# A change to a kernel

A Trainium2 kernel in raw Bass. Each change is traced through the code before it is run; then its result is given, and at the end why.

## The inputs

The reference program's inputs, by name, type and shape:

~~~text
x: float32 [1, 2048, 256]
ctx_1024: float32 [1, 1601, 256]
mask_1x1xSxS2_ik0: int32 [1, 1, 2048, 1601]
L0_attn_Wq: float32 [256, 256]
L0_attn_Wk: float32 [256, 256]
L0_attn_Wv: float32 [256, 256]
L0_attn_q_gamma: float32 [16]
L0_attn_q_beta: float32 [16]
L0_attn_k_gamma: float32 [16]
L0_attn_k_beta: float32 [16]
L0_attn_Wo: float32 [256, 256]
L0_attn_bo: float32 [256]
L0_xattn_Wq: float32 [256, 256]
L0_xattn_bq: float32 [256]
L0_xattn_Wk: float32 [256, 256]
L0_xattn_bk: float32 [256]
L0_xattn_Wv: float32 [256, 256]
L0_xattn_bv: float32 [256]
L0_xattn_Wo: float32 [256, 256]
L0_xattn_bo: float32 [256]
L0_ffn_weight: float32 [256, 256]
L0_ffn_bias: float32 [256]
L1_attn_w_attn: float32 [768, 256]
L1_attn_b_attn: float32 [768]
L1_attn_w_proj: float32 [256, 256]
L1_attn_b_proj: float32 [256]
L1_attn_w_fc: float32 [1024, 256]
L1_attn_b_fc: float32 [1024]
L1_attn_w_mlp_proj: float32 [256, 1024]
L1_attn_b_mlp_proj: float32 [256]
L1_xattn_q_w: float32 [256, 256]
L1_xattn_q_b: float32 [256]
L1_xattn_k_w: float32 [256, 256]
L1_xattn_k_b: float32 [256]
L1_xattn_v_w: float32 [256, 256]
L1_xattn_v_b: float32 [256]
L1_xattn_o_w: float32 [256, 256]
L1_xattn_o_b: float32 [256]
L1_ffn_gate_w: float32 [8, 256]
L1_ffn_gate_bias: float32 [8]
L1_ffn_w1: float32 [8, 512, 256]
L1_ffn_w2: float32 [8, 256, 512]
L1_ffn_w3: float32 [8, 512, 256]
L1_ffn_sw1: float32 [512, 256]
L1_ffn_sw2: float32 [256, 512]
L1_ffn_sw3: float32 [512, 256]
~~~

## The kernel

This version passes the check below. Parts that the changes do not touch are left out, as marked.

~~~python
from contextlib import ExitStack, contextmanager
import numpy as np
import concourse.bass as bass
from concourse import mybir
F32 = mybir.dt.float32
BF16 = mybir.dt.bfloat16
F32R = mybir.dt.float32r
I32 = mybir.dt.int32
I16 = mybir.dt.int16
FP8 = mybir.dt.float8e4
ALU = mybir.AluOpType
ACT = mybir.ActivationFunctionType
AX = mybir.AxisListType.X
RMAX = bass.bass_isa.ReduceOp.max
P = 128
S = 2048
S2 = 1601
D = 256
H = 16
HD = D // H
NT = S // P
NT2 = -(-S2 // P)
NC = D // P
CH = 512
HALF = S // 2
SUB = HALF // 4
PARTS = [0, 1, 2, 0, 1, 0], [0, 0, 0, 1, 1, 2]
KQ = HD * 6
# ... lines 29 to 34 left out
FIRST_SEMAPHORE, PHASE_SEMAPHORES = 160, 30
PHASES_SO_FAR = {}
def tiles(n, w):
    return [(a, min(w, n - a)) for a in range(0, n, w)]
@contextmanager
def phase(nc):
    number = nc.next_id()
    turns = PHASES_SO_FAR[id(nc)] = PHASES_SO_FAR.get(id(nc), 0) + 1
    first = FIRST_SEMAPHORE + PHASE_SEMAPHORES * (turns % 2)
    sems = []
    def sem(name):
        assert len(sems) < PHASE_SEMAPHORES
        sems.append(nc.alloc_semaphore(name=f"{name}_{number}", num=first + len(sems)))
        return sems[-1]
# ... lines 49 to 53 left out
    def __init__(self, eng, sem, start=0):
        self.eng, self.sem, self.n = eng, sem, start
# ... lines 56 to 59 left out
def load_phase(nc, e):
    with phase(nc) as sem:
        loaded = sem("loaded")
        with nc.Block() as block:
            @block.sync
            def _(sp):
                pairs = [(e.ident, e.d["ident"])]
                pairs += [(e.wide[:, i * P:(i + 1) * P], e.d[n]) for i, n in enumerate(("masked", "upper", "lower"))]
                pairs += [(e.x_nat, e.d["x"].rearrange("(t p) c -> p t c", p=P)),
                          (e.xT, e.d["xT"].rearrange("(k p) t -> p k t", p=P))]
                for dst, src in pairs:
                    sp.dma_start(dst, src).then_inc(loaded, 16)
                sp.wait_ge(loaded, 16 * len(pairs))
            @block.vector
            def _(dve):
# ... lines 75 to 80 left out
                nc.vector.tensor_copy(e.ident16, e.ident)
                for i, dst in enumerate((e.big16, e.upper16, e.lower16)):
                    nc.vector.tensor_copy(dst, e.wide[:, i * P:(i + 1) * P])
def transpose_phase(nc, e, src, dst):
    with phase(nc) as sem:
        turned = sem("turned")
        with nc.Block() as block:
            groups = [(c, g) for g in range(NT // 4) for c in range(NC)]
            @block.tensor
            def _(pe):
                for b, (c, g) in enumerate(groups):
                    for i in range(4):
                        last = nc.tensor.transpose(e.ps[:, b, i * P:(i + 1) * P],
                                                   src[:, 4 * g + i, c * P:(c + 1) * P], e.ident)
                    last.then_inc(turned, 1)
            @block.vector
            def _(dve):
                for b, (c, g) in enumerate(groups):
                    if b % 2 == 0:
                        dve.wait_ge(turned, b + 1)
                        nc.vector.tensor_copy(dst[:, c, g * CH:(g + 1) * CH], e.ps[:, b, :])
            @block.scalar
            def _(act):
                for b, (c, g) in enumerate(groups):
# ... lines 105 to 129 stand in the diff
            def _(pe):
                if loads:
                    pe.wait_ge(loaded, 16 * len(loads))
                for i, (w, bias, scale, src, dst, o, a, n) in enumerate(work):
                    if i >= 8:
                        pe.wait_ge(whole, i - 7)
                    if w is None:
                        for t in range(n // P):
                            last = nc.tensor.transpose(e.ps[:, i % 8, t * P:(t + 1) * P],
                                                       src[:, a // P + t, o * P:(o + 1) * P], e.ident)
                    else:
                        for c in range(NC):
                            last = nc.tensor.matmul(e.ps[:, i % 8, 0:n], w[:, c, o * P:(o + 1) * P],
                                                    src[:, c, a:a + n], start=(c == 0), stop=(c == NC - 1))
                    last.then_inc(made, 1)
            @block.vector
            def _(dve):
                if loads:
                    dve.wait_ge(loaded, 16 * len(loads))
                def take(i):
                    w, bias, scale, src, dst, o, a, n = work[i]
# ... lines 151 to 154 left out
                    if bias is None:
                        nc.vector.tensor_scalar(full, e.ps[:, i % 8, 0:n], scale, None, ALU.mult).then_inc(whole, 1)
                    else:
                        nc.vector.tensor_scalar(full, e.ps[:, i % 8, 0:n], bias[:, o:o + 1], scale,
                                                ALU.add, ALU.mult).then_inc(whole, 1)
# ... lines 160 to 171 left out
            def _(act):
                def cut(i, part, src, count, done):
                    n = work[i][-1]
                    act.wait_ge(count, i + 1)
                    nc.scalar.activation(e.parts[i % SLOTS][:, part, 0:n], src[i % SLOTS][:, 0:n], ACT.Copy).then_inc(done, 1)
# ... lines 177 to 184 left out
            def _(pool):
                for i, (w, bias, scale, src, dst, o, a, n) in enumerate(work):
# ... lines 187 to 189 left out
def attention_phase(nc, e, keys, causal, masked, value, masks_ahead=False):
    steps = []
    for half in range(2):
        for t, (a, n) in enumerate(tiles(keys, P)):
            first = max(0, a - half * HALF) if causal else 0
            if first < HALF:
                steps.append((half, t, first, n))
    ns = len(steps)
    half_end = [max(i for i, s in enumerate(steps) if s[0] == half) for half in range(2)]
    units = []
    for t in range(NT):
        if causal:
            pieces = tiles((t + 1) * P, CH)
        else:
            pieces = tiles(keys, -(-keys // -(-keys // CH)))
        units += [(t, i, a, w) for i, (a, w) in enumerate(pieces)]
    nu = len(units)
    assert nu % 2 == 0
    pieces_max = max(u[1] for u in units) + 1
    n_units = nu + 1
    p_slots = 4
    lead = (0.34 if causal else 0.2 if not masked else 0.16) * sum(HALF - s[2] for s in steps)
    width = [HALF - s[2] for s in steps]
    turn = max(i for i in range(ns) if sum(width[i + 1:ns - 2]) >= lead)
# ... lines 214 to 216 left out
    for n, i in enumerate(order):
        upto = nu * sum(width[j] for j in order[:n + 1]) // sum(width[j] for j in order)
# ... lines 219 to 223 left out
    with phase(nc) as sem:
        sp_waited = sem("sp_waited")
        stacks_in = sem("stacks_in")
        max_out, max_in = sem("max_out"), sem("max_in")
        unit_ready, unit_used, unit_seen = sem("unit_ready"), sem("unit_used"), sem("unit_seen")
        s_ready, exp_done, pv_done = sem("s_ready"), sem("exp_done"), sem("pv_done")
        v_ready = sem("v_ready")
# ... lines 231 to 244 stand in the diff
            def heads(eng, body):
                body(0, (0, 1, 2), False, True, True)
                body(1, (1, 2, 0), True, True, True)
                with eng.Fori(0, (H - 4) // 3) as three:
                    for j in range(3):
# ... lines 250 to 252 left out
            def masks_before(h):
                return h if isinstance(h, int) and h < 2 else 2 * h - 2
            def p_slot(h, i):
                if i >= p_slots:
                    return i % p_slots, h * ns + i - p_slots + 1
                before = max(j for j in range(ns) if j % p_slots == i)
                return i, (h - 1) * ns + before + 1
            @block.sync
            def _(sp):
                def load(h, buf):
                    for stack, parts, src, n in ((e.ks[buf], PARTS[0], e.kd, keys), (e.qs[buf], PARTS[1], e.qd, S)):
                        for slot, part in enumerate(parts):
                            sp.dma_start(stack[slot * HD:(slot + 1) * HD, 0:n],
                                         src[part, bass.ds(h * HD, HD), 0:n]).then_inc(stacks_in, 16)
                def place_max(h, buf, before):
                    sp.wait_ge(max_chain, h * 4 + 4)
                    sp.sem_inc(sp_waited, 1)
                    if before:
# ... lines 271 to 275 left out
                    sp.dma_start(e.qs[buf][KQ:KM, :], e.md.rearrange("s t q -> s (t q)")).then_inc(max_in, 16)
                def body(h, bufs, has_last, has_next, has_second):
                    if has_second:
                        if has_last:
                            sp.wait_ge(pv_done, h * ns)
                            sp.sem_inc(sp_waited, 1)
# ... lines 282 to 289 stand in the diff
                heads(sp, body)
            @block.gpsimd
            def _(pool):
                def values(h, buf):
                    for t, k, n in [(0, keys // P, P)] + ([(keys // P, 1, keys % P)] if keys % P else []):
                        last = nc.gpsimd.tensor_copy(e.vbuf[buf][0:n, t:t + k, 0:HD],
                                                     e.vall[0:n, t:t + k, bass.ds(h * HD, HD)])
                    last.then_inc(v_ready, 1)
                def body(h, bufs, has_last, has_next, has_second):
# ... lines 299 to 302 left out
                    if masks_ahead:
                        if isinstance(h, int) and h == 1:
                            pool.wait_ge(mask_added, 1)
                        add_mask(h)
                        if has_next and not (isinstance(h, int) and h < 2):
                            one_mask(h - 2, S2 - (NT2 - 1) * P if isinstance(h, int) and h == NT2 + 1 else P)
                def stage(src, rows, width):
                    nc.gpsimd.dma_start(e.mask_stage.bitcast(I32)[0:rows, 0:width], src).then_inc(mask_in, 16)
                def add_mask(t):
                    stage(e.d["mask"][bass.ds(t * P, P), :], P, S2)
                def one_mask(t, rows):
                    number = 2 * t + 3
                    full, given = e.mask_stage[0:rows, 0:S], e.mask_stage.bitcast(I32)[0:rows, 0:S]
                    pool.wait_ge(mask_added, t + 3)
                    pool.sem_inc(pool_waited, 1)
                    stage(e.d["maskT"][bass.ds(t * P, rows), :], rows, S)
                    pool.wait_ge(mask_in, 16 * (number + 1))
# ... lines 320 to 328 left out
                pool.wait_ge(v_kept, len(v_tiles))
# ... lines 330 to 332 left out
            def _(act):
                def body(h, bufs, has_last, has_next, has_second):
                    for i, (half, t, first, n) in enumerate(steps):
# ... lines 336 to 339 left out
                        nc.scalar.activation(e.prob[slot][0:n, first:HALF], S_PS[i % 2][0:n, first:HALF],
                                             ACT.Exp).then_inc(exp_done, 1)
                for t, (a, n) in enumerate(v_tiles):
                    act.wait_ge(v_made, t + 1)
                    nc.scalar.activation(e.vall[0:n, t, :], V_PS(t), ACT.Copy).then_inc(v_kept, 1)
# ... lines 345 to 357 stand in the diff
                    if diagonal:
                        last = nc.tensor.matmul(M_PS[u % 2][:, w - P:w], e.ident16, e.upper16,
# ... lines 360 to 366 stand in the diff
                    half, t, first, n = steps[i]
                    if before or i >= 2:
                        pe.wait_ge(exp_done, h * ns + i - 1)
                    if i == 0:
                        pe.wait_ge(max_in, 16 * (h + 1))
                    kt = e.ks[buf][0:KM, t * P:t * P + n]
                    on_diagonal = causal and t * P >= half * HALF
                    for b in range(2):
                        lo = max(first, b * CH)
                        if lo >= (b + 1) * CH:
# ... lines 377 to 379 left out
                        diagonal = on_diagonal and lo == first
                        last = nc.tensor.matmul(S_PS[i % 2][0:n, lo:(b + 1) * CH], kt,
                                                e.qs[buf][0:KM, half * HALF + lo:half * HALF + (b + 1) * CH],
                                                start=True, stop=not (diagonal or masked))
                        if diagonal:
                            last = nc.tensor.matmul(S_PS[i % 2][0:n, lo:lo + P], e.ident16, e.lower16,
                                                    start=False, stop=True)
                        if masked:
                            last = nc.tensor.matmul(S_PS[i % 2][0:n, lo:(b + 1) * CH], e.big16[0:n, 0:n],
                                                    e.mask_one[0:n, t, half * HALF + lo:half * HALF + (b + 1) * CH],
                                                    start=False, stop=True)
                    last.then_inc(s_ready, 1)
                def product(h, buf, i, before):
                    half, t, first, n = steps[i]
                    pe.wait_ge(exp_done, h * ns + i + 1)
                    if t == 0:
                        if half == 0:
                            pe.wait_ge(v_ready, h + 1)
                        if before:
                            pe.wait_ge(o_done, (h - 1) * 2 + half + 1)
                    slot = i % p_slots
                    for j in range(4):
                        lo = max(first - j * SUB, 0)
                        if lo >= SUB:
                            continue
                        stop = t == (half * HALF + (j + 1) * SUB) // P - 1 if causal else i == half_end[half]
                        last = nc.tensor.matmul(O_PS[half][32 * j:32 * j + 32, lo:SUB], e.vbuf[buf][0:n, t, :],
# ... lines 407 to 415 left out
                def body(h, bufs, has_last, has_next, has_second):
                    for i in range(ns):
# ... lines 418 to 426 left out
                        def some(n):
                            for _ in range(min(n, len(now))):
                                unit(*now.pop(0))
# ... lines 430 to 433 left out
                        elif has_next:
# ... lines 435 to 438 left out
                        if i == half_end[0] + 2:
                            turn_out(h, 0)
                        if i == 3 and has_last:
                            turn_out(h - 1, 1)
                    if not has_next:
# ... lines 444 to 463 stand in the diff
                pe.wait_ge(ones_set, 3)
                pe.wait_ge(v_kept, len(v_tiles))
                scores(0, 0, 0, before=False)
                scores(0, 0, 1, before=False)
# ... lines 468 to 480 stand in the diff
                                                       scale=1.0, scalar=-3.0e38, op0=ALU.add, op1=ALU.max,
                                                       accum_out=e.mpart[:, t, i:i + 1]).then_inc(unit_used, 1)
# ... lines 483 to 493 stand in the diff
                    chain.link(nc.vector.tensor_scalar(e.mrow[:, 0, :], turned, -1.0, None, ALU.mult))
# ... lines 495 to 501 stand in the diff
                    nc.vector.tensor_copy(e.osb[half], O_PS[half][:, 0:SUB]).then_inc(o_copied, 1)
                def normalise(h, half):
                    dve.wait_ge(o_turned, h * 2 + half + 1)
                    turned = O_PS[half][:, SUB:2 * SUB].rearrange("p (c j r) -> p j c r", c=2, j=4)
                    nc.vector.reciprocal(e.rsum, turned[:, :, :, HD]).then_inc(norm_chain, 1)
# ... lines 507 to 510 left out
                def body(h, bufs, has_last, has_next, has_second):
                    for i in range(ns):
# ... lines 513 to 516 left out
                        if has_next and i in late:
                            for u in range(*late[i]):
                                unit(h + 1, u)
# ... lines 520 to 523 left out
                        if has_second and i in early:
                            for u in range(*early[i]):
                                unit(h + 2, u)
# ... lines 527 to 530 left out
                        if i == 7 and masks_ahead:
                            dve.wait_ge(mask_in, 16 * (masks_before(h) + 1))
                            nc.vector.tensor_scalar(e.mask_add[:, bass.ds(h, 1), :].rearrange("p o n -> p (o n)"),
                                                    e.mask_stage.bitcast(I32)[:, 0:S2], 0.0, MASKED,
                                                    ALU.is_equal, ALU.mult).then_inc(mask_added, 1)
                    if not has_next:
                        copy_out(h, 1)
                        normalise(h, 1)
                nc.vector.memset(e.mpart, -3.0e38).then_inc(mpart_set, 1)
# ... lines 540 to 547 stand in the diff
                    unit(1, u)
                heads(dve, body)
def rope_phase(nc, e):
    G = 4
    N = G * 2 * H
    groups = NT // G
    with phase(nc) as sem:
# ... lines 555 to 557 left out
        with nc.Block() as block:
            loads = [(e.w_a[:, :, 0:D], e.d["L0_attn_Wq"]), (e.w_a[:, :, D:2 * D], e.d["L0_attn_Wk"]),
# ... lines 560 to 563 left out
            n_loads = len(loads) + len(small)
            def group_ps(g):
                return e.ps[:, (g % 2) * G:(g % 2) * G + G, :].rearrange("p t (r d) -> p (t r) d", d=HD)
# ... lines 567 to 569 left out
            def _(sp):
                for dst, src in loads[:2]:
                    sp.dma_start(dst, src.rearrange("(k p) o -> p k o", p=P)).then_inc(loaded, 16)
                for dst, src in loads[2:]:
                    sp.dma_start(dst, src).then_inc(loaded, 16)
                for dst, name in small:
                    sp.dma_start(dst, e.d[name].partition_broadcast(P)).then_inc(loaded, 16)
            @block.tensor
            def _(pe):
                pe.wait_ge(loaded, 16 * n_loads)
                for g in range(groups):
                    if g >= 2:
                        pe.wait_ge(centred, g - 1)
                    for i in range(G):
                        t = g * G + i
                        for c in range(NC):
                            last = nc.tensor.matmul(e.ps[:, (g % 2) * G + i, :], e.xT[:, c, t * P:(t + 1) * P],
# ... lines 587 to 589 left out
            def _(act):
                for g in range(groups):
# ... lines 592 to 596 left out
                    nc.scalar.activation(e.r_std[g % 2], e.r_var[g % 2], ACT.Sqrt, bias=e.eps5, scale=1.0 / HD).then_inc(rooted, 1)
            @block.gpsimd
            def _(pool):
                chain = Chain(pool, pool_sem)
                for g in range(groups):
# ... lines 602 to 607 left out
                    chain.link(nc.gpsimd.tensor_tensor(four, four, e.gamma.unsqueeze(1).broadcast_to([P, G, 2 * D]), ALU.mult))
                    nc.gpsimd.tensor_tensor(four, four, e.beta.unsqueeze(1).broadcast_to([P, G, 2 * D]), ALU.add).then_inc(scaled, 1)
            @block.vector
            def _(dve):
# ... lines 612 to 617 left out
                def norm(g):
                    ps = group_ps(g)
                    dve.wait_ge(made, g + 1)
                    chain.link(nc.vector.tensor_reduce(e.r_sum[g % 2], ps, AX, ALU.add))
                    nc.vector.scalar_tensor_tensor(out=rows(e.r_xc[g % 2]), in0=e.r_sum[g % 2].unsqueeze(2).broadcast_to([P, N, HD]),
                                                   scalar=-1.0 / HD, in1=ps, op0=ALU.mult, op1=ALU.add).then_inc(centred, 1)
# ... lines 624 to 626 left out
                    nc.vector.tensor_reduce(e.r_var[g % 2], rows(e.r_sq[g % 2]), AX, ALU.add).then_inc(spread, 1)
# ... lines 628 to 650 left out
def output_phase(nc, e, loads, products, addend, bias_row, total, normed, eps, scale=None):
    with phase(nc) as sem:
# ... lines 653 to 655 left out
        with nc.Block() as block:
            store = normed is None
            dst = e.cn if store else normed
            @block.sync
            def _(sp):
                for d, s in loads:
                    sp.dma_start(d, s).then_inc(loaded, 16)
                if store:
                    for t in range(0, NT, 4):
                        sp.wait_ge(normed_sem, t + 4)
                        sp.dma_start(e.out.rearrange("(t p) c -> p t c", p=P)[:, t:t + 4, :],
                                     dst[:, t:t + 4, :]).then_inc(stored, 16)
                    sp.wait_ge(stored, 16 * NT // 4)
            @block.gpsimd
            def _(pool):
                if bias_row is not None and scale is None:
                    pool.wait_ge(loaded, 16 * len(loads))
                    for t in range(NT):
                        nc.gpsimd.tensor_tensor(total[:, t, :], addend[:, t, :], bias_row, ALU.add).then_inc(biased, 1)
            @block.tensor
            def _(pe):
                if products is None:
                    return
                if loads:
                    pe.wait_ge(loaded, 16 * len(loads))
                for t in range(NT):
                    if t >= 8:
                        pe.wait_ge(used, t - 7)
                    products(t, e.ps[:, t % 8, 0:D]).then_inc(made, 1)
            @block.vector
            def _(dve):
                chain = Chain(dve, chain_sem)
                if loads:
                    dve.wait_ge(loaded, 16 * len(loads))
                for t in range(NT):
                    y = total[:, t, :]
                    if products is not None:
                        dve.wait_ge(made, t + 1)
                        ps = e.ps[:, t % 8, 0:D]
                        if scale is not None:
                            nc.vector.scalar_tensor_tensor(out=e.rounded[t % 2], in0=ps, scalar=scale, in1=bias_row,
                                                           op0=ALU.mult, op1=ALU.add).then_inc(used, 1)
                            dve.wait_ge(used, t + 1)
                            chain.link(nc.vector.tensor_tensor(y, addend[:, t, :], e.rounded[t % 2], ALU.add))
                        else:
# ... lines 701 to 704 left out
                            nc.vector.tensor_tensor(y, ps, a[:, t, :], ALU.add).then_inc(used, 1)
# ... lines 706 to 718 left out
def fp8_phase(nc, e):
    with phase(nc) as sem:
        loaded, amax, chain_sem, reduced = sem("loaded"), sem("amax"), sem("chain"), sem("reduced")
        with nc.Block() as block:
            w = e.w_a[:, :, 0:D]
            jobs = [(e.xT[:, c, a:a + n], e.xq[:, c, a:a + n], 0) for c in range(NC) for a, n in tiles(S, CH)]
            jobs += [(w[:, c, :], e.wq[:, c, :], 1) for c in range(NC)]
            @block.sync
            def _(sp):
                sp.dma_start(w, e.d["L0_ffn_weight"].rearrange("(k p) o -> p k o", p=P)).then_inc(loaded, 16)
                sp.dma_start(e.b_row, e.d["L0_ffn_bias"].partition_broadcast(P)).then_inc(loaded, 16)
# ... lines 730 to 756 left out
def mlp_phase(nc, e):
    nf = FF // P
    with phase(nc) as sem:
        loaded, up_ready, act_done, down_ready, added = (sem(n) for n in (
            "loaded", "up_ready", "act_done", "down_ready", "added"))
        with nc.Block() as block:
# ... lines 763 to 806 left out
            def _(dve):
                for t in range(NT):
                    dve.wait_ge(down_ready, t + 1)
                    nc.vector.tensor_tensor(e.vall[:, t, :], e.vall[:, t, :], e.ps[:, 4 + t % 4, 0:D],
                                            ALU.add).then_inc(added, 1)
def gate_phase(nc, e):
    E = NE - 1
    with phase(nc) as sem:
        loaded, made, exped, chain_sem, copied = sem("loaded"), sem("made"), sem("exped"), sem("chain"), sem("copied")
        centred = sem("centred")
        with nc.Block() as block:
            shape3, shape4 = [P, NT, E], [P, NT, E, E]
            @block.sync
            def _(sp):
                sp.dma_start(e.w_gate, e.d["L1_ffn_gate_w"].rearrange("(k p) o -> p k o", p=P)).then_inc(loaded, 16)
                sp.dma_start(e.b_gate, e.d["L1_ffn_gate_bias"].partition_broadcast(P)).then_inc(loaded, 16)
                sp.dma_start(e.below, e.d["below"].partition_broadcast(P)).then_inc(loaded, 16)
# ... lines 824 to 863 left out
def moe_phase(nc, e):
    ni = INTER // P
    nch = S // CH
    with phase(nc) as sem:
# ... lines 868 to 872 left out
        with nc.Block() as block:
# ... lines 874 to 884 left out
            def _(sp):
                def load(x):
                    for dst, name in zip(e.moe_in, ("w1", "w3", "w2")):
                        src = e.d["moe_" + name]
                        rows = src.shape[0] // NE
                        sp.dma_start(dst, src[bass.ds(x * rows, rows), :].rearrange("(k p) o -> p k o", p=P)).then_inc(weights_in, 16)
# ... lines 891 to 961 left out
            def _(act):
                def silu(k, i, started):
# ... lines 964 to 966 left out
                    nc.scalar.activation(e.moe_s[i % 2], e.ps[:, 2 * (i % 2), :], ACT.Silu).then_inc(silu_done, 1)
# ... lines 968 to 970 left out
                def body(x, par):
                    for c in range(nch):
                        first = x * nch * ni + c * ni
# ... lines 974 to 980 left out
                for c in range(nch):
                    for h in range(NC):
                        cols = slice(c * CH, (c + 1) * CH)
                        nc.scalar.activation(e.x_parts[0][:, h, cols], e.xT[:, h, cols], ACT.Copy).then_inc(x_rounded, 1)
                experts(act, body)
            @block.vector
            def _(dve):
# ... lines 988 to 995 left out
                def add(x, par, c):
                    dve.wait_ge(weight_col, x + 1)
                    for t in range(4):
# ... lines 999 to 1003 left out
                        nc.vector.scalar_tensor_tensor(out=tile, in0=e.ps[:, 4 + t, 0:D],
                                                       scalar=e.comb_x[par][:, c * 4 + t:c * 4 + t + 1], in1=tile,
                                                       op0=ALU.mult, op1=ALU.add).then_inc(y_added, 1)
# ... lines 1007 to 1021 left out
def build(nc, dram, out):
    e = Env()
    e.d, e.out = dram, out
    with ExitStack() as ctx, ExitStack() as early:
        def sb(name, cols, dt=F32, rows=P, until=ctx):
            return until.enter_context(nc.sbuf_tensor(name, [rows, cols], dt))[:, :]
        def dr(name, shape, dt):
            return nc.dram_tensor(name, shape, dt, kind="Internal").ap()
        e.qd, e.kd = dr("q_parts", (3, D, S), BF16), dr("k_parts", (3, D, S), BF16)
# ... lines 1031 to 1036 left out
        e.xT = halves(sb("xT", NC * S))
# ... lines 1038 to 1041 left out
        e.ident16, e.big16 = sb("ident16", P, BF16), sb("big16", P, BF16)
        e.upper16, e.lower16 = sb("upper16", P, BF16), sb("lower16", P, BF16)
        e.b_row = sb("b_row", D)
        e.bv_row = sb("bv_row", D)
        bcol = sb("bcol", 4)
        e.bq_col, e.bk_col = bcol[:, 0:2], bcol[:, 2:4]
        e.mpart = sb("mpart", NT * 4).rearrange("p (t i) -> p t i", i=4)
# ... lines 1049 to 1053 left out
        e.scrap = sb("scrap", 4 * CH, BF16).rearrange("p (s n) -> p s n", s=4)
# ... lines 1055 to 1061 left out
        e.ps = ctx.enter_context(nc.psum_tensor("ps", [P, 8, CH], F32))
# ... lines 1063 to 1071 left out
        e.w_v = halves(wbuf[:, 1024:1536])
        e.w_o = halves(wbuf[:, 1536:2048])
        s16 = stacks.bitcast(BF16)
        e.ks = [s16[:, i * S:(i + 1) * S] for i in range(3)]
        e.qs = [s16[:, (3 + i) * S:(4 + i) * S] for i in range(3)]
        e.prob = [probs[:, i * HALF:(i + 1) * HALF] for i in range(4)]
        e.ctxT = probs[:, 0:NC * S2].rearrange("p (k n) -> p k n", k=NC)
# ... lines 1079 to 1083 left out
        e.mask_add = arena[:, 0:NT * S2 // 2].bitcast(BF16).rearrange("p (t n) -> p t n", t=NT)
# ... lines 1085 to 1088 left out
        e.wide = arena[:, 0:3 * P]
# ... lines 1090 to 1094 left out
        e.qkn = take(NT * 2 * D).rearrange("p (t c) -> p t c", t=NT)
# ... lines 1096 to 1103 left out
        e.xq = arena[:, 0:S].bitcast(BF16).rearrange("p (k n) -> p k n", k=NC)
        e.wq = arena[:, S:S + D].bitcast(BF16).rearrange("p (k n) -> p k n", k=NC)
        rounded = arena[:, S + D:S + 2 * D].bitcast(BF16)
        e.rounded = [rounded[:, i * D:(i + 1) * D] for i in range(2)]
        a = 0
        e.w_fc = take(NC * FF).rearrange("p (k n) -> p k n", k=NC)
        e.w_mp = take(FF // P * D).rearrange("p (k n) -> p k n", n=D)
        e.hT = [take(FF // P * CH).rearrange("p (f n) -> p f n", n=CH) for _ in range(2)]
# ... lines 1112 to 1124 left out
        def expert_memory():
            early.close()
            def weights(pool):
                return [pool[:, 0:NC * INTER].rearrange("p (k n) -> p k n", k=NC),
                        pool[:, NC * INTER:2 * NC * INTER].rearrange("p (k n) -> p k n", k=NC),
                        pool[:, 2 * NC * INTER:].rearrange("p (k n) -> p k n", n=D)]
            whole = 2 * NC * INTER + INTER // P * D
            e.moe_in = weights(vf[:, 0:whole])
            e.moe_s = [vf[:, whole + i * CH:whole + (i + 1) * CH] for i in range(2)]
            e.moe_w = [[weights(sb(f"moe_w{par}{part}", whole, F32R)) for part in range(2)] for par in range(2)]
            e.moe_h = [[sb(f"moe_h{par}{part}", INTER // P * CH, F32R).rearrange("p (i n) -> p i n", n=CH)
                        for part in range(2)] for par in range(2)]
            e.moe_f = [sb(f"moe_f{i}", CH) for i in range(2)]
            e.x_parts = [sb(f"x_part{i}", NC * S, F32R).rearrange("p (k n) -> p k n", k=NC) for i in range(2)]
        d = dram
        def mat(dst, name):
            return dst, d[name].rearrange("(k p) o -> p k o", p=P)
        def row(dst, name):
            return dst, d[name].partition_broadcast(P)
        def col(dst, name):
            return dst, d[name + "_col"]
        def from_xT(w):
            def products(t, bank):
                for c in range(NC):
                    last = nc.tensor.matmul(bank, e.xT[:, c, t * P:(t + 1) * P], w[:, c, :],
# ... lines 1150 to 1152 left out
        def quantised(t, bank):
            for c in range(NC):
                last = nc.tensor.matmul(bank, e.xq[:, c, t * P:(t + 1) * P], e.wq[:, c, :],
                                        start=(c == 0), stop=(c == NC - 1))
            return last
        q_scale = HD ** -0.5
# ... lines 1159 to 1167 stand in the diff
        def cross(names, masked):
            wq, bq, wk, bk, wv, bv, wo, bo = names
# ... lines 1170 to 1177 stand in the diff
        cross(["L0_xattn_" + n for n in ("Wq", "bq", "Wk", "bk", "Wv", "bv", "Wo", "bo")], True)
        transpose_phase(nc, e, e.x_nat, e.xT)
        fp8_phase(nc, e)
        output_phase(nc, e, [], quantised, e.x_nat, e.b_row, e.x_nat, e.x_nat, e.eps5, scale=e.descale2)
        output_phase(nc, e, [], None, None, None, e.x_nat, e.cn, e.eps10)
        transpose_phase(nc, e, e.cn, e.xT)
        w, b = d["L1_attn_w_attn"], d["L1_attn_b_attn"]
# ... lines 1185 to 1193 stand in the diff
        transpose_phase(nc, e, e.cn, e.xT)
        mlp_phase(nc, e)
        sum_phase(nc, e, [row(e.b_row, "L1_attn_b_mlp_proj")])
        output_phase(nc, e, [], None, None, None, e.x_nat, e.x_nat, e.eps5)
        cross(["L1_xattn_" + n for n in ("q_w", "q_b", "k_w", "k_b", "v_w", "v_b", "o_w", "o_b")], False)
        transpose_phase(nc, e, e.x_nat, e.xT)
# ... lines 1200 to 1203 left out
def sum_phase(nc, e, loads):
    with phase(nc) as sem:
        loaded, first = sem("loaded"), sem("first")
        with nc.Block() as block:
            @block.sync
            def _(sp):
                for dst, src in loads:
                    sp.dma_start(dst, src).then_inc(loaded, 16)
            @block.gpsimd
            def _(pool):
                pool.wait_ge(loaded, 16 * len(loads))
                for t in range(NT):
                    nc.gpsimd.tensor_tensor(e.vall[:, t, :], e.vall[:, t, :], e.b_row, ALU.add).then_inc(first, 1)
            @block.vector
            def _(dve):
                for t in range(NT):
                    dve.wait_ge(first, t + 1)
                    nc.vector.tensor_tensor(e.x_nat[:, t, :], e.x_nat[:, t, :], e.vall[:, t, :], ALU.add)
_TRANSPOSED = ["L0_attn_Wq", "L0_attn_Wk", "L0_attn_Wv", "L0_attn_Wo", "L0_xattn_Wq", "L0_xattn_Wk",
# ... lines 1223 to 1229 left out
def constants():
    f = np.float32
    rows, cols = np.arange(P)[:, None], np.arange(P)[None, :]
    theta = np.arange(S, dtype=f)[:, None] * np.exp(-(np.arange(0, HD, 2, dtype=f) / f(HD)) * f(np.log(10000.0)))
# ... lines 1234 to 1236 left out
    return {
        "ident": np.eye(P, dtype=f), "masked": f(MASKED) * np.eye(P, dtype=f),
# ... lines 1239 to 1243 left out
def kernel(**inputs):
# ... lines 1245 to 1250 left out
    laid["xT"] = a["x"][0].T
    laid["ctxT"] = a["ctx_1024"][0].T
# ... lines 1253 to 1261 left out
        both = np.concatenate([a["L1_ffn_" + name], a["L1_ffn_s" + name][None]])
# ... lines 1263 to 1271 left out
~~~

## The check

Each version is built for the chip and then run in the instruction-level simulator with its race detector on. The run must end, and the outputs must be finite and agree with the reference within bounds. A version can fail by a data race, a semaphore race, a deadlock, NaN or inf, wrong values, a read of memory that it has not written, or a refusal by the build. The simulator fills memory that was never written with NaN and refuses most reads of bytes that still belong to an earlier tile.

## Change 1, to the kernel above

~~~diff
--- before.py
+++ after.py
@@ -105,25 +105,29 @@
                     if b % 2 == 1:
                         act.wait_ge(turned, b + 1)
                         nc.scalar.activation(dst[:, c, g * CH:(g + 1) * CH], e.ps[:, b, :], ACT.Copy)
-def split_phase(nc, e, loads, jobs):
+def split_phase(nc, e, loads, ahead, jobs):
     work = [(w, bias, scale, src, dst, o, a, n)
             for w, bias, scale, src, length, dst in jobs
             for o in range(NC) for a, n in tiles(length, CH)]
     with phase(nc) as sem:
         loaded, made, whole, high, rest, middle, low = (sem(n) for n in (
             "loaded", "made", "whole", "high", "rest", "middle", "low"))
+        ahead_in = sem("ahead_in")
         stored = [sem(f"stored{i}") for i in range(SLOTS)]
         with nc.Block() as block:
             @block.sync
             def _(sp):
                 for dst, src in loads:
                     sp.dma_start(dst, src).then_inc(loaded, 16)
+                for dst, src in ahead:
+                    sp.dma_start(dst, src).then_inc(ahead_in, 16)
                 for i, (w, bias, scale, src, dst, o, a, n) in enumerate(work):
                     sp.wait_ge(low, i + 1)
                     sp.wait_ge(middle, i + 1)
                     sp.wait_ge(high, i + 1)
                     sp.dma_start(dst.rearrange("s r t -> r s t")[o * P:(o + 1) * P, :, a:a + n],
                                  e.parts[i % SLOTS][:, :, 0:n]).then_inc(stored[i % SLOTS], 16)
+                sp.wait_ge(ahead_in, 16 * len(ahead))
                 for j in range(SLOTS):
                     sp.wait_ge(stored[j], 16 * len(range(j, len(work), SLOTS)))
             @block.tensor
@@ -231,14 +235,22 @@
         o_copied, o_turned, o_done = sem("o_copied"), sem("o_turned"), sem("o_done")
         max_chain, norm_chain = sem("max_chain"), sem("norm_chain")
         mpart_set, ones_set = sem("mpart_set"), sem("ones_set")
-        w_in, v_made, v_kept = sem("w_in"), sem("v_made"), sem("v_kept")
+        wide_ready, wide_used = sem("wide_ready"), sem("wide_used")
+        v_made, v_kept = sem("v_made"), sem("v_kept")
         mask_in, mask_added, mask_chain, pool_waited = (sem(n) for n in (
             "mask_in", "mask_added", "mask_chain", "pool_waited"))
-        v_loads, v_weights, v_source, v_bias = value
+        v_weights, v_source, v_bias = value
         v_tiles = tiles(keys, P)
         with nc.Block() as block:
+            W_PS = [e.ps[:, 3 * i:3 * i + 3, :].rearrange("p a b -> p (a b)") for i in range(2)]
+            wides = []
+            for t in range(NT):
+                n = (t + 1) * P if causal else keys
+                wides += [(t, i, a, w) for i, (a, w) in enumerate(tiles(n, n if n <= 3 * CH else -(-n // 2)))]
             def V_PS(t):
-                return e.ps[0:v_tiles[t][1], t % 4, 0:D]
+                return e.ps[0:v_tiles[t][1], 6 + t % 2, 0:D]
+            def number(h, u):
+                return h * n_units + u - nu
             S_PS = [e.ps[:, 0:2, :].rearrange("p a b -> p (a b)"), e.ps[:, 2:4, :].rearrange("p a b -> p (a b)")]
             M_PS = [e.ps[:, 4, :], e.ps[:, 5, :]]
             O_PS = [e.ps[:, 6, :], e.ps[:, 7, :]]
@@ -282,8 +294,6 @@
                         load(h + 2, bufs[2])
                     if has_next:
                         place_max(h + 1, bufs[1], True)
-                for dst, src in v_loads:
-                    sp.dma_start(dst, src).then_inc(w_in, 16)
                 load(0, 0)
                 load(1, 1)
                 place_max(0, 0, False)
@@ -345,13 +355,22 @@
                 heads(act, body)
             @block.tensor
             def _(pe):
-                def unit(h, buf, u, before=True):
+                def wide(k):
+                    t, i, first, width = wides[k]
+                    if k >= 2:
+                        pe.wait_ge(wide_used, k - 1)
+                    for a, w in tiles(width, CH):
+                        diagonal = causal and first + a + w == (t + 1) * P
+                        last = nc.tensor.matmul(W_PS[k % 2][:, a:a + w], e.qs[0][0:KQ, t * P:(t + 1) * P],
+                                                e.ks[0][0:KQ, first + a:first + a + w], start=True, stop=not diagonal)
+                        if diagonal:
+                            last = nc.tensor.matmul(W_PS[k % 2][:, a + w - P:a + w], e.ident16, e.upper16,
+                                                    start=False, stop=True)
+                    last.then_inc(wide_ready, 1)
+                def unit(h, buf, u):
                     t, i, a, w = units[u]
-                    g = h * n_units + u
-                    if u >= 2:
-                        pe.wait_ge(unit_used, g - 1)
-                    elif before:
-                        pe.wait_ge(unit_used, g - u)
+                    g = number(h, u)
+                    pe.wait_ge(unit_used, g - 1 if u >= 2 else g - u)
                     diagonal = causal and a + w == (t + 1) * P
                     last = nc.tensor.matmul(M_PS[u % 2][:, 0:w], e.qs[buf][0:KQ, t * P:(t + 1) * P],
                                             e.ks[buf][0:KQ, a:a + w], start=True, stop=not diagonal)
@@ -360,7 +379,8 @@
                                                 start=False, stop=True)
                     last.then_inc(unit_ready, 1)
                 def turn_max(h):
-                    pe.wait_ge(unit_used, h * n_units + nu - 1)
+                    if not (isinstance(h, int) and h == 0):
+                        pe.wait_ge(unit_used, number(h, nu) - 1)
                     pe.wait_ge(max_chain, h * 4 + 1)
                     nc.tensor.transpose(M_PS[nu % 2][0:NT, 0:P], e.mfin, e.ident).then_inc(unit_ready, 1)
                 def scores(h, buf, i, before=True, between=None):
@@ -444,20 +464,21 @@
                         turn_out(h, 1)
                 def value_tile(t):
                     a, n = v_tiles[t]
-                    if t >= 4:
-                        pe.wait_ge(v_kept, t - 3)
+                    if t >= 2:
+                        pe.wait_ge(v_kept, t - 1)
                     for c in range(NC):
                         last = nc.tensor.matmul(V_PS(t), v_source[:, c, a:a + n], v_weights[:, c, :],
                                                 start=(c == 0), stop=(c == NC - 1 and not v_bias))
                     if v_bias:
                         last = nc.tensor.matmul(V_PS(t), e.ones_row[0:1, 0:n], e.bv_row[0:1, :], start=False, stop=True)
                     last.then_inc(v_made, 1)
-                pe.wait_ge(w_in, 16 * len(v_loads))
-                for t in range(len(v_tiles)):
+                for t in range(4):
                     value_tile(t)
                 pe.wait_ge(stacks_in, 16 * 24)
-                for u in range(nu):
-                    unit(0, 0, u, before=False)
+                for k in range(len(wides)):
+                    wide(k)
+                    if 4 + k < len(v_tiles):
+                        value_tile(4 + k)
                 turn_max(0)
                 for u in range(early_units):
                     unit(1, 1, u)
@@ -468,13 +489,25 @@
                 heads(pe, body)
             @block.vector
             def _(dve):
-                def unit(h, u, before=True):
+                def wide(k):
+                    t, i, a, w = wides[k]
+                    dve.wait_ge(wide_ready, k + 1)
+                    if masked:
+                        if k >= 2:
+                            dve.wait_ge(wide_used, k - 1)
+                        unused = e.scrap[:, 2 * (k % 2):2 * (k % 2) + 2, :].rearrange("p s n -> p (s n)")[:, 0:w]
+                        nc.vector.tensor_tensor_reduce(out=unused, in0=W_PS[k % 2][:, 0:w], in1=e.mask_add[:, t, a:a + w],
+                                                       scale=1.0, scalar=-3.0e38, op0=ALU.add, op1=ALU.max,
+                                                       accum_out=e.mpart[:, t, i:i + 1]).then_inc(wide_used, 1)
+                    else:
+                        nc.vector.tensor_reduce(e.mpart[:, t, i:i + 1], W_PS[k % 2][:, 0:w], AX, ALU.max).then_inc(wide_used, 1)
+                def unit(h, u):
                     t, i, a, w = units[u]
-                    g = h * n_units + u
+                    g = number(h, u)
                     dve.wait_ge(unit_ready, g + 1)
                     src = M_PS[u % 2][:, 0:w]
                     if masked:
-                        if before or u >= 4:
+                        if u >= 4 or not (isinstance(h, int) and h == 1):
                             dve.wait_ge(unit_used, g - 3)
                         dve.sem_inc(unit_seen, 1)
                         nc.vector.tensor_tensor_reduce(out=e.scrap[:, u % 4, 0:w], in0=src, in1=e.mask_add[:, t, a:a + w],
@@ -483,11 +516,14 @@
                     else:
                         nc.vector.tensor_reduce(e.mpart[:, t, i:i + 1], src, AX, ALU.max).then_inc(unit_used, 1)
                 def finish_max(h):
-                    dve.wait_ge(unit_used, h * n_units + nu)
+                    if isinstance(h, int) and h == 0:
+                        dve.wait_ge(wide_used, len(wides))
+                    else:
+                        dve.wait_ge(unit_used, number(h, nu))
                     nc.vector.tensor_reduce(e.mfin, e.mpart[:, :, 0:pieces_max], AX, ALU.max).then_inc(max_chain, 1)
                 def cut_max(h, before=True):
                     chain = Chain(dve, max_chain, h * 4 + 1)
-                    dve.wait_ge(unit_ready, h * n_units + nu + 1)
+                    dve.wait_ge(unit_ready, number(h, nu) + 1)
                     turned = M_PS[nu % 2][0:NT, 0:P]
                     if before:
                         dve.wait_ge(max_out, 16 * h)
@@ -495,7 +531,7 @@
                     chain.link(nc.vector.scalar_tensor_tensor(out=e.mrest, in0=turned, scalar=-1.0,
                                                               in1=e.mrow[:, 0, :], op0=ALU.mult, op1=ALU.subtract))
                     nc.vector.tensor_copy(e.mrow[:, 1, :], e.mrest).then_inc(unit_used, 1)
-                    dve.wait_ge(unit_used, h * n_units + nu + 1)
+                    dve.wait_ge(unit_used, number(h, nu) + 1)
                     nc.vector.tensor_tensor(e.mrow[:, 2, :], e.mrest, e.mrow[:, 1, :], ALU.subtract).then_inc(max_chain, 1)
                 def copy_out(h, half):
                     dve.wait_ge(pv_done, h * ns + half_end[half] + 1)
@@ -540,8 +576,8 @@
                 for ks in e.ks:
                     nc.vector.memset(ks[KQ:KM, :], 1.0).then_inc(ones_set, 1)
                 dve.wait_ge(mpart_set, 1)
-                for u in range(nu):
-                    unit(0, u, before=False)
+                for k in range(len(wides)):
+                    wide(k)
                 finish_max(0)
                 cut_max(0, before=False)
                 for u in range(early_units):
@@ -1159,9 +1195,9 @@
         wq_a, wk_a = e.w_a[:, :, 0:D], e.w_a[:, :, D:2 * D]
         load_phase(nc, e)
         rope_phase(nc, e)
-        split_phase(nc, e, [], [(None, None, q_scale, e.qkn[:, :, 0:D], S, e.qd),
+        split_phase(nc, e, [], [mat(e.w_v, "L0_attn_Wv")], [(None, None, q_scale, e.qkn[:, :, 0:D], S, e.qd),
                                 (None, None, 1.0, e.qkn[:, :, D:2 * D], S, e.kd)])
-        attention_phase(nc, e, S, True, False, ([mat(e.w_v, "L0_attn_Wv")], e.w_v, e.xT, False), masks_ahead=True)
+        attention_phase(nc, e, S, True, False, (e.w_v, e.xT, False), masks_ahead=True)
         transpose_phase(nc, e, e.cn, e.xT)
         output_phase(nc, e, [mat(e.w_o, "L0_attn_Wo"), row(e.b_row, "L0_attn_bo")], from_xT(e.w_o),
                      e.x_nat, e.b_row, e.x_nat, e.x_nat, e.eps5)
@@ -1170,8 +1206,9 @@
             transpose_phase(nc, e, e.x_nat, e.xT)
             split_phase(nc, e, [mat(wq_a, wq), mat(wk_a, wk), col(e.bq_col, bq), col(e.bk_col, bk),
                                 (e.ctxT, d["ctxT"].rearrange("(k p) t -> p k t", p=P))],
+                        [mat(e.w_v, wv), row(e.bv_row, bv)],
                         [(wq_a, e.bq_col, q_scale, e.xT, S, e.qd), (wk_a, e.bk_col, 1.0, e.ctxT, S2, e.kd)])
-            attention_phase(nc, e, S2, False, masked, ([mat(e.w_v, wv), row(e.bv_row, bv)], e.w_v, e.ctxT, True))
+            attention_phase(nc, e, S2, False, masked, (e.w_v, e.ctxT, True))
             transpose_phase(nc, e, e.cn, e.xT)
             output_phase(nc, e, [mat(e.w_o, wo), row(e.b_row, bo)], from_xT(e.w_o), e.x_nat, e.b_row,
                          e.x_nat, e.x_nat, e.eps5)
@@ -1185,9 +1222,10 @@
         split_phase(nc, e, [(e.w_a, w[:, 0:2 * D].rearrange("(k p) o -> p k o", p=P)),
                             (e.bq_col, d["L1_attn_b_attn_col"][:, 0:NC]),
                             (e.bk_col, d["L1_attn_b_attn_col"][:, NC:2 * NC])],
+                    [(e.w_v, w[:, 2 * D:3 * D].rearrange("(k p) o -> p k o", p=P)),
+                     (e.bv_row, b[2 * D:3 * D].partition_broadcast(P))],
                     [(wq_a, e.bq_col, q_scale, e.xT, S, e.qd), (wk_a, e.bk_col, 1.0, e.xT, S, e.kd)])
-        attention_phase(nc, e, S, True, False, ([(e.w_v, w[:, 2 * D:3 * D].rearrange("(k p) o -> p k o", p=P)),
-                                                 (e.bv_row, b[2 * D:3 * D].partition_broadcast(P))], e.w_v, e.xT, True))
+        attention_phase(nc, e, S, True, False, (e.w_v, e.xT, True))
         transpose_phase(nc, e, e.cn, e.xT)
         output_phase(nc, e, [mat(e.w_o, "L1_attn_w_proj"), row(e.b_row, "L1_attn_b_proj")], from_xT(e.w_o),
                      e.x_nat, e.b_row, e.vall, e.cn, e.eps10)
~~~

### Trace

1. Hunks in order.
   - `split_phase` gains `ahead`, the semaphore `ahead_in`, extra SP loads and a final SP wait.
   - `attention_phase` drops `w_in` and adds `wide_ready` and `wide_used`. It adds `W_PS` (banks 0-2 and 3-5), `wides` and `number`, and `V_PS` moves from banks 0-3 to 6-7.
   - SP loses the `v_loads` DMAs.
   - PE gains `wide`; `unit` and `turn_max` are renumbered. `value_tile` now has depth 2 and is interleaved with the wides.
   - DVE gains `wide`; `unit`, `finish_max` and `cut_max` are renumbered, and the head-0 loop uses wides.
   - Three call sites change for `split_phase` and `attention_phase`.

2. `ahead` loads. SP issues `e.w_v` and, in the two biased forms, `e.bv_row`, on `ahead_in`, then `sp.wait_ge(ahead_in, 16 * len(ahead))`. That is 16 for the first call and 32 for the others, the full total, so partial counts from two DMAs cannot satisfy it.
   - Does anything in the split read or write those bytes? `w_v` is `wbuf[:, 1024:1536]`. `w_a` spans NC*2D = 1024 columns; its definition is left out, but `w_v` and `w_a` were both live before in separate uses. `bv_row` has its own `sb("bv_row", D)`. The printed split work reads `w_a`, the bias columns, `xT`, `ctxT`, `qkn` and `ident`.
   - Who orders the load before the PE read in attention? SP waits inside the block, and the read is in a later block. `load_phase` hands `ident` to later phases in this form. The Block exit code is not printed, but the passing kernel's `ident` transposes carry no other wait.

3. Semaphore budget. Attention, as printed: 1+1+2+3+3+1 = 11, plus o_* = 14, chains 16, sets 18, wide pair 20, v pair 22, mask four 26. The limit is 30. Split has 8 plus SLOTS; SLOTS is not printed, but it would need to exceed 22 to fail, and each slot is a three-part buffer.

4. Wide shapes.
   - Causal: t = 0..11 gives n = 128..1536, one piece each. t = 12..15 gives n = 1664..2048 halved to 832, 896, 960, 1024. That makes 12 + 8 = 20 wides.
   - Non-causal: 1601 > 1536, so 801 and 800, 32 wides.
   - The largest is 1536 fp32 = exactly three banks. `tiles(width, CH)` keeps each matmul in one bank.
   - Diagonal: t = 4, n = 640 gives chunks 512 and 128; the second has 0+512+128 = 640 and the mask goes to columns 512:640, one bank. t = 12, second piece: first = 832, chunks 512 and 320; 832+512+320 = 1664, mask at 704:832, in the second bank. Every last chunk is at least 128 wide. Each bank has one `start=True`, and the mask adds with `start=False` on set bits.

5. Wide buffers. PE at k = 0, 1 needs no wait: banks 0-5 are idle at phase start. k = 2 waits `wide_used` 1, k = 19 waits 18; both mean wide k-2 was consumed. DVE waits `wide_ready` k+1. While PE writes one trio DVE reads the other, so no shared bank.
   - `value_tile` uses bank 6 + t%2. t = 2 waits `v_kept` 1, t = 15 waits 14, so tile t-2 has left. ACT reads one of banks 6 and 7 after `v_made`. These are disjoint from the wides.
   - Are all value tiles issued? Four first, then 4+k for k up to 11 (16 tiles) or 8 (13 tiles); 20 or 32 wides suffice.

6. Is there a cycle? ACT's `v_kept` needs only `v_made`. DVE's wides need `wide_ready`, `mpart_set`, and in the masked form its own `wide_used`. PE needs `stacks_in` 16*24, which is 12 DMAs for each of two `load` calls on SP, now issued first. No engine waits on a later item of PE.

7. Masked wide output. `unused` joins two scrap rows: 2*512 = 1024 elements against w = 801. k%2 picks rows 0-1 or 2-3, and k >= 2 waits `wide_used` k-1, which orders the rewrite. Operands are one PSUM and one SBUF input; the Trainium skill's PSUM page allows VectorE at most one tensor from PSUM, so this is legal. `mask_add[:, t, 801:1601]` ends at S2.

8. `mpart`. Wide writes i = 0 or 1; the other columns hold the memset -3e38, and DVE waits `mpart_set`. `finish_max(0)` waits `wide_used` at `len(wides)`, so all accumulators have landed. Its reduction over `pieces_max` = 4 columns yields the row maximum.

9. Numbering. `number(0, nu)` = 0 and `number(1, u)` = u+1.
   - PE `turn_max(0)` waits only `max_chain` 1. Is bank 4, part of `W_PS[1]`, free? `max_chain` comes from `finish_max(0)`, which waited for every wide, so yes. It raises `unit_ready` to 1.
   - DVE `cut_max(0)` waits `unit_ready` 1, and the `mrow[:, 1, :]` copy raises `unit_used` to 1. The next wait is for 1.
   - `unit(1, 0)` on PE waits g-u = 1, after both reads of `turned`, which were linked by `chain`. `unit(1, 1)` also waits 1; u = 2 waits 2, meaning `unit(1, 0)` is done. The last, u = nu-1, has g = nu and waits nu-1.
   - `turn_max(1)` waits number-1 = nu: cut 1 plus nu-1 units, so bank 4's user nu-2 is consumed. `finish_max(1)` waits nu+1, all of them. For h = 2, `number(2, 0)` = nu+2, the two earlier cuts plus nu units, and u = 0 waits that, so it is consistent. Symbolic h only shifts by the constant nu.

10. DVE scrap for heads. h = 1, u < 4 skips the own-engine wait; is the earlier scrap write from wides ordered? `finish_max(0)` waited for `wide_used` on the same engine. u = 4 has g-3 = 2, which is unit u = 0 finished after the cut. For h = 2, u = 0: g-3 = nu-1 covers units 0..nu-3 of head 1, including the earlier user of row 0 only if that user is at most nu-3. With nu = 64 (16*4, masked), row 0 was last used by u = 60, and row 3 at u = 3 by 63: g-3 = 66 = 1+64+1, so 63 is covered. For row 0, 63 covers u up to 61.

11. Does `number` clash? In `one_mask`, `number = 2 * t + 3` is local and used only there.

12. Later users of the moved banks. `O_PS` is banks 6-7; `product` comes after `pe.wait_ge(v_kept, len(v_tiles))`. `S_PS` banks 0-3: `scores(0, 0, 0)` follows `turn_max(0)`, hence all wides. `ctxT` shares `probs`; ACT's exp needs `s_ready`, which follows that same `v_kept` wait, after every value matmul.

13. `ones_row` and `bv_row` are read by the early value tiles. `bv_row` is covered in step 2. The `ones_row` writer is left out; the old code also read it after a wait for `w_in` only, which orders no DVE or Pool write.

14. Call sites: all three `split_phase` calls pass `ahead` before `jobs`, and all three `attention_phase` values have three elements.

15. No fault stands. The riskiest new access is the transpose into bank 4 while wides were held in banks 3-5; `dve.wait_ge(wide_used, len(wides))` ahead of the `max_chain` increment closes it. Left-out lines that might count `unit_used` in the old numbering remain a residual risk. The forecast is a pass.

Verdict before the run: it passes the check (chance of passing: 84 in 100).

### Result

The version passed the check.

## Why change 1 passed

A near version failed with a data race:

~~~text
PsumBankConflict: PSUM bank conflict (core 0): Activation READ(ps) and the earlier PE WRITE(ps) both use PSUM bank 3, partitions 0-31, and nothing orders them: the earlier instruction is PE instruction #167 and engine Activation is only synchronized with PE instructions through #162.
Prior Instruction I-1908 :  PE Matmult out=[dt.float32@ps_set+1536:[[4096, 128], [1, 128]]] in=[dt.bfloat16@upper16_set:[[128, 128], [1, 128]], dt.bfloat16@ident16_set:[[128, 128], [1, 128]]] start_tensor_calc=False stop_tensor_calc=True tile_size=(128, 128) tile_position=(0, 0)  update:S[wide_ready_673]++1
[cut]
~~~

From that version to this one (the hunks that bear on the fault; 3 others are left out):

~~~diff
--- before.py
+++ after.py
@@ -243,10 +243,11 @@
         v_tiles = tiles(keys, P)
         with nc.Block() as block:
-            W_PS = [e.ps[:, 4 * i:4 * i + 4, :].rearrange("p a b -> p (a b)") for i in range(2)]
-            wide_widths = [(t + 1) * P if causal else keys for t in range(NT)]
-            wide_free = sum(w <= 3 * CH + P for w in wide_widths)
-            v_first = max(0, len(v_tiles) - wide_free)
+            W_PS = [e.ps[:, 3 * i:3 * i + 3, :].rearrange("p a b -> p (a b)") for i in range(2)]
+            wides = []
+            for t in range(NT):
+                n = (t + 1) * P if causal else keys
+                wides += [(t, i, a, w) for i, (a, w) in enumerate(tiles(n, n if n <= 3 * CH else -(-n // 2)))]
             def V_PS(t):
-                return e.ps[0:v_tiles[t][1], 3 + 4 * (t % 2), P:P + D]
+                return e.ps[0:v_tiles[t][1], 6 + t % 2, 0:D]
             def number(h, u):
                 return h * n_units + u - nu
@@ -355,13 +356,14 @@
             @block.tensor
             def _(pe):
-                def wide(t):
-                    if t >= 2:
-                        pe.wait_ge(wide_used, t - 1)
-                    for a, w in tiles(wide_widths[t], CH):
-                        diagonal = causal and a + w == (t + 1) * P
-                        last = nc.tensor.matmul(W_PS[t % 2][:, a:a + w], e.qs[0][0:KQ, t * P:(t + 1) * P],
-                                                e.ks[0][0:KQ, a:a + w], start=True, stop=not diagonal)
+                def wide(k):
+                    t, i, first, width = wides[k]
+                    if k >= 2:
+                        pe.wait_ge(wide_used, k - 1)
+                    for a, w in tiles(width, CH):
+                        diagonal = causal and first + a + w == (t + 1) * P
+                        last = nc.tensor.matmul(W_PS[k % 2][:, a:a + w], e.qs[0][0:KQ, t * P:(t + 1) * P],
+                                                e.ks[0][0:KQ, first + a:first + a + w], start=True, stop=not diagonal)
                         if diagonal:
-                            last = nc.tensor.matmul(W_PS[t % 2][:, a + w - P:a + w], e.ident16, e.upper16,
+                            last = nc.tensor.matmul(W_PS[k % 2][:, a + w - P:a + w], e.ident16, e.upper16,
                                                     start=False, stop=True)
                     last.then_inc(wide_ready, 1)
@@ -471,15 +473,16 @@
                         last = nc.tensor.matmul(V_PS(t), e.ones_row[0:1, 0:n], e.bv_row[0:1, :], start=False, stop=True)
                     last.then_inc(v_made, 1)
-                for t in range(v_first):
+                for t in range(4):
                     value_tile(t)
                 pe.wait_ge(stacks_in, 16 * 24)
-                for t in range(NT):
-                    wide(t)
-                    if v_first + t < len(v_tiles):
-                        value_tile(v_first + t)
+                for k in range(len(wides)):
+                    wide(k)
+                    if 4 + k < len(v_tiles):
+                        value_tile(4 + k)
                 turn_max(0)
                 for u in range(early_units):
                     unit(1, 1, u)
                 pe.wait_ge(ones_set, 3)
+                pe.wait_ge(v_kept, len(v_tiles))
                 scores(0, 0, 0, before=False)
                 scores(0, 0, 1, before=False)
~~~

The place most easily broken is PSUM bank sharing between the wide score products, which DVE reads, and the value tiles, which ACT reads.

In the near version `W_PS` covered banks 0-3 and 4-7, and `V_PS` was `3 + 4 * (t % 2)`, columns `P:P + D`. `wide_free` counts 13 causal widths up to 1664, so `v_first` is 3 and value tile 14 follows wide 11, in bank 3, columns 128:384. Wide 12 then writes four chunks (512, 512, 512, 128) and the `upper16` mask, whose output `ps_set+1536` is column 0 of bank 3.

The message names that `upper16` write, PE #167, with ACT synchronized through #162. Five instructions separate them, exactly wide 12's; the ACT read is therefore likely tile 14's. `wide` waits only for `wide_used`, never `v_kept`. The columns are disjoint, but the PSUM skill page states that two engines in one bank and quadrant collide whatever the columns, and the message applies the same bank rule.

Here `W_PS` is `3 * i:3 * i + 3`, banks 0-5, and `V_PS` is `6 + t % 2`. Halving widths above `3 * CH` keeps each wide within 1536 columns. Tile t waits for `v_kept` t-1 before reusing its bank, and `pe.wait_ge(v_kept, len(v_tiles))` precedes `scores` and `product`.

On a chip. No chip run of this version is shown, and a pass in the simulator leaves that open.

The trace in hindsight. Step 5 decided it: wides in banks 0-5, value tiles in 6 and 7, with waits on `wide_used` and `v_kept`. Step 4 supplies the 1536-column limit that keeps each trio separate. 

Step 15 ranked the transpose into bank 4 as riskiest; its closing line holds, while the near version broke at the place step 5 covers.

Steps 2, 3, 9 and 13 rested on left-out lines: the Block exit, the base of `w_a`, SLOTS, `Chain`, and the writer of `ones_row`. The pass settles these for the simulator, as it does step 15's doubt about unseen uses of the old numbering.

To carry over. When a change repacks PSUM so that PE products read by one engine sit beside products read by another, list the banks each occupies at its widest: disjoint columns of one bank and quadrant still need a wait between PE's write and the other engine's read.
